# A change to a kernel

A Trainium2 kernel in raw Bass. Each change is traced through the code before it is run; then its result is given, and at the end why.

## The inputs

From the reference program:

~~~python
kernel_name = 'mk_xattn_ffn_d4_seqx_r8_7e9906'
~~~

The reference program's inputs, by name, type and shape:

~~~text
x: float32 [8, 128, 256]
ctx_2048: float32 [8, 128, 256]
L0_xattn_ln_w: float32 [256]
L0_xattn_ln_b: float32 [256]
L0_xattn_wq: float32 [2048, 256]
L0_xattn_wq_scale: float32 []
L0_xattn_q_in_scale: float32 [256]
L0_xattn_wqx: float32 [2048, 256]
L0_xattn_wqx_scale: float32 []
L0_xattn_qx_in_scale: float32 [256]
L0_xattn_wk: float32 [1024, 256]
L0_xattn_wk_scale: float32 []
L0_xattn_k_in_scale: float32 [256]
L0_xattn_wv: float32 [1024, 256]
L0_xattn_wv_scale: float32 []
L0_xattn_v_in_scale: float32 [256]
L0_xattn_w_kv_x: float32 [2048, 256]
L0_xattn_qln_w: float32 [128]
L0_xattn_qln_b: float32 [128]
L0_xattn_kln_w: float32 [128]
L0_xattn_kln_b: float32 [128]
L0_xattn_qxln_w: float32 [128]
L0_xattn_qxln_b: float32 [128]
L0_xattn_kxln_w: float32 [128]
L0_xattn_kxln_b: float32 [128]
L0_xattn_wproj: float32 [256, 4096]
L0_xattn_proj_w_scale: float32 []
L0_xattn_proj_in_scale: float32 []
L0_xattn_proj_smooth: float32 [4096]
L0_ffn_gate_weight: float32 [32, 256]
L0_ffn_gate_up_proj: float32 [32, 192, 256]
L0_ffn_down_proj: float32 [32, 256, 96]
L0_ffn_layer_alpha: float32 []
L1_xattn_q_w: float32 [256, 2048]
L1_xattn_q_b: float32 [2048]
L1_xattn_k_w: float32 [256, 2048]
L1_xattn_k_b: float32 [2048]
L1_xattn_v_w: float32 [256, 2048]
L1_xattn_v_b: float32 [2048]
L1_xattn_ki_w: float32 [256, 2048]
L1_xattn_ki_b: float32 [2048]
L1_xattn_vi_w: float32 [256, 2048]
L1_xattn_vi_b: float32 [2048]
L1_xattn_o_w: float32 [2048, 256]
L1_xattn_o_b: float32 [256]
L1_xattn_nq_s: float32 [2048]
L1_xattn_nkt_s: float32 [2048]
L1_xattn_nki_s: float32 [2048]
L1_ffn_Wr: float32 [256, 8]
L1_ffn_br: float32 [8]
L1_ffn_Wd: float32 [8, 256, 16]
L1_ffn_bd: float32 [8, 16]
L1_ffn_Wu: float32 [8, 16, 256]
L1_ffn_bu: float32 [8, 256]
L2_xattn_Wh: float32 [2, 128, 128]
L2_xattn_wg_w: float32 [256, 256]
L2_xattn_wo_w: float32 [256, 256]
L2_xattn_gn_gamma: float32 [256]
L2_xattn_gn_beta: float32 [256]
L2_ffn_w1: float32 [1024, 256]
L2_ffn_w2: float32 [256, 1024]
L3_xattn_Wq: float32 [256, 2048]
L3_xattn_Wk: float32 [256, 512]
L3_xattn_Wv: float32 [256, 512]
L3_xattn_Wo: float32 [2048, 256]
L3_xattn_q_norm_w: float32 [128]
L3_xattn_k_norm_w: float32 [128]
L3_ffn_gate_w: float32 [8, 256]
L3_ffn_w1: float32 [8, 256, 176]
L3_ffn_w2: float32 [8, 176, 256]
L3_ffn_w3: float32 [8, 256, 176]
L3_ffn_sw1: float32 [256, 176]
L3_ffn_sw2: float32 [176, 256]
L3_ffn_sw3: float32 [256, 176]
~~~

## The kernel

This version passes the check below. Parts that the changes do not touch are left out, as marked.

~~~python
from contextlib import ExitStack, contextmanager
import concourse.bass as bass
import numpy as np
from concourse import mybir
from concourse.alu_op_type import AluOpType as ALU
F32 = mybir.dt.float32
F32R = mybir.dt.float32r
BF16 = mybir.dt.bfloat16
U16 = mybir.dt.uint16
ACT = mybir.ActivationFunctionType
X = mybir.AxisListType.X
P = 128
TILES = 8
D = 256
KC = D // P
BANK = 512
HU = BANK // P
# ... lines 18 to 27 left out
    def sb(self, name, shape, dtype=F32):
        return self.ctx.enter_context(self.nc.sbuf_tensor(f"{self.phase}_{name}", [P] + list(shape), dtype))
    def bank(self, name):
        return self.ctx.enter_context(self.nc.psum_tensor(name, [P, BANK], F32))
    def sem(self, name):
        return self.nc.alloc_semaphore(name=name)
# ... lines 34 to 46 left out
def along(vec, n):
    return vec.unsqueeze(2).broadcast_to([P, vec.shape[1], n])
# ... lines 49 to 61 left out
    at, start = {}, 0
    for name, n in list(VECTORS.items()) + [(s, 1) for s in SCALARS]:
        at[name] = (start, n)
# ... lines 65 to 67 left out
class Resident:
    def __init__(self, mem):
        self.x = mem.sb("x", [TILES, D])
        self.ident = mem.sb("ident", [P])
        self.ones = mem.sb("ones", [P])
        self.minus_half = mem.sb("minus_half", [TILES])
        self.ident16 = mem.sb("ident16", [P], BF16)
        self.stats = mem.sb("token_stats", [TILES, 6])
        self.moments = mem.sb("token_moments", [TILES, 2])
        self.f_var = mem.sb("f_var", [TILES])
        self.f_rstd = mem.sb("f_rstd", [TILES])
        self.rank = mem.sb("rank", [32])
        self.cols = mem.sb("cols", [N_COLUMNS])
        self.first_xn_t = self.first_up = None
        self.first_up_loaded = mem.sem("first_up_loaded")
        self.first_up_made = mem.sem("first_up_made")
        self.wa = None
        self.wb = mem.sb("weights_b", [8192])
        self.banks = [mem.bank(f"bank{i}") for i in range(8)]
    def col(self, name, i=0, n=1):
        start = COLUMNS[name][0] + i
        return self.cols[:, start:start + n]
# ... lines 90 to 105 left out
def march(vts, steps, work):
    last = max(s for _, due in work for s in due)
    for g in range(vts * steps + last):
        for function, due in work:
            for k, s in enumerate(due):
                b, left = divmod(g - s, steps)
                if left == 0 and 0 <= b < vts:
                    function(b, k)
class Steady:
    def __init__(self, mem, name, per_tile, before=0):
        self.sem = mem.sem(name)
        self.per_tile, self.before = per_tile, before
    def at(self, b, count):
        return b * self.per_tile + count - self.before
    def wait(self, eng, value):
        if value > 0:
            eng.wait_ge(self.sem, value)
def layer0_attention(nc, top, res, w, before):
# ... lines 124 to 133 left out
    with phase_memory(nc, "l0a") as mem:
# ... lines 135 to 386 left out
        def _(v):
# ... lines 388 to 408 left out
            v.engine_nop().then_inc(scales_ready, 1)
            v.wait_ge(token_rstd_ready, 1)
            for t in range(TILES):
                v.tensor_scalar(rows[:, t, :], res.x[:, t, :], res.moments[:, t, 0:1], token_rstd[:, t:t + 1],
                                ALU.subtract, ALU.mult).then_inc(rows_ready, 1)
# ... lines 414 to 419 left out
            v.tensor_tensor(kx_heads, kx_heads, along(kx_mean[:].rearrange("p c h -> p (c h)"), P),
                            ALU.subtract).then_inc(kx_ready, 1)
            def centre(n):
# ... lines 423 to 437 left out
                for c in range(KC):
                    done = v.scalar_tensor_tensor(part[:, c, :, :], part[:, c, :, :], in_scale[:, which, c:c + 1],
                                                  along(w_mean[:, c, :], P), ALU.mult, ALU.subtract)
                done.then_inc(w_centred, 1)
            def low(n):
# ... lines 443 to 445 left out
                if kind == "v":
                    v.wait_ge(kv_loaded["v"], 32)
                    for c in range(KC):
                        done = v.scalar_tensor_tensor(wv[1][:, c, cols], raw_kv["v"][:, c, cols], in_scale[:, 3, c:c + 1],
                                                      wv[0][:, c, cols].bitcast(F32), ALU.mult, ALU.subtract)
                else:
                    parts, raw = (wq, raw_q) if kind == "q" else (wk, raw_kv["k"])
                    done = v.tensor_tensor(parts[1][:, :, cols], raw[:, :, cols], parts[0][:, :, cols].bitcast(F32),
                                           ALU.subtract)
                done.then_inc(w_low, 1)
# ... lines 456 to 480 left out
            def normalise(b, n):
                m = b * NN + n
                rstd_ready.wait(v, m + 1)
                turned.wait(v, m - 1)
                if n in (0, 1) and b == 0:
                    v.wait_ge(rows_turned, TILES)
                v.tensor_tensor(heads(norm_rows[:, m % 2, :]), heads(bank_of(b, NORMED[n])),
                                along(head_rstd[:, m % 2, :], P), ALU.mult).then_inc(norm_done.sem, 1)
# ... lines 489 to 501 left out
            def add_to_x(b, _):
# ... lines 503 to 508 left out
            def first_rows(k):
# ... lines 510 to 513 left out
                for t in (2 * k - 2, 2 * k - 1):
                    v.tensor_scalar(f_rows[:, t, :], res.x[:, t, :], res.moments[:, t, 0:1], f_rstd[:, t:t + 1],
                                    ALU.subtract, ALU.mult).then_inc(f_rows_ready, 1)
# ... lines 517 to 541 left out
        def _(act):
# ... lines 543 to 546 left out
            for t in range(TILES):
                act.wait_ge(rows_turned, t + 1)
                for c in range(KC):
                    done = act.activation(ln_t[:, c, t * P:(t + 1) * P], proj_bank[t % 2][:, c * P:(c + 1) * P],
                                          ACT.Identity, scale=res.col("L0_xattn_ln_w", c), bias=res.col("L0_xattn_ln_b", c))
                done.then_inc(ln_ready, 1)
            act.wait_ge(scales_ready, 1)
            def high(n):
                kind, u, core = chunk_kind(n)
                cols = slice(u * BANK, (u + 1) * BANK)
                if kind == "v":
                    act.wait_ge(kv_loaded["v"], 32)
                    for c in range(KC):
                        done = act.activation(wv[0][:, c, cols], raw_kv["v"][:, c, cols], ACT.Copy,
                                              scale=in_scale[:, 3, c:c + 1])
                else:
# ... lines 563 to 566 left out
                    done = act.activation(parts[0][:, :, cols], raw[:, :, cols], ACT.Copy)
                done.then_inc(w_high, 1)
            def out_high(p, a):
# ... lines 570 to 572 left out
                rows_of = slice(a * HU, (a + 1) * HU)
                act.activation(wp[0][:, rows_of, :], raw_p[:, rows_of, :], ACT.Copy).then_inc(p_high, 1)
# ... lines 575 to 579 left out
            def keep_values(b, n):
                projected.wait(act, projected.at(b, PLAIN[n] + 1))
                mixed.wait(act, mixed.at(b - 1, 2 * n + 2))
                act.activation(values[:, n, :], bank_of(b, PLAIN[n])[:], ACT.Copy).then_inc(values_done.sem, 1)
# ... lines 584 to 596 left out
            def exponentials(b, a):
# ... lines 598 to 601 left out
                for h in range(HU):
                    done = act.activation(probs[:, a % 2, h * P:(h + 1) * P], score_bank[:, h * P:(h + 1) * P],
                                          ACT.Exp, bias=neg_max[:, a, h:h + 1], accum_out=row_sum[:, a, h:h + 1])
                done.then_inc(exp_done.sem, 1)
            def keep_probs(b, a):
                probs_turned.wait(act, probs_turned.at(b, a + 1))
                mixed.wait(act, mixed.at(b, a))
                act.activation(probs_t[:], probs_bank[:], ACT.Copy).then_inc(probs_t_ready.sem, 1)
# ... lines 610 to 624 left out
            def scale_probs(b, a):
                inv_ready.wait(act, inv_ready.at(b, a + 1))
                for h in range(HU):
                    pr = probs[:, a % 2, h * P:(h + 1) * P]
                    done = act.activation(pr, pr, ACT.Copy, scale=row_inv[:, a, h:h + 1])
                done.then_inc(probs_ready.sem, 1)
# ... lines 631 to 643 left out
        def _(g):
# ... lines 645 to 647 left out
            def round_to(value, step, out, n, taken=None):
                g.drain()
                done = g.tensor_tensor(stepped[:, 0:n], value, step, ALU.add)
                if taken:
                    done.then_inc(taken, 1)
# ... lines 653 to 674 left out
            def out_low(p, a):
                g.wait_ge(p_high, p * NA + a + 1)
                rows_of = slice(a * HU, (a + 1) * HU)
                g.tensor_tensor(wp[1][:, rows_of, :], raw_p[:, rows_of, :], wp[0][:, rows_of, :].bitcast(F32),
                                ALU.subtract).then_inc(p_low, 1)
# ... lines 680 to 691 left out
class Gate:
    def __init__(self, mem, res, name, n, weights, norm, bank):
        self.res, self.n, self.weights, self.norm, self.bank = res, n, weights, norm, bank
# ... lines 695 to 697 left out
        self.row = [mem.sb(f"{name}_row{i}", [TILES]) for i in range(2)]
# ... lines 699 to 714 left out
    def softmax(self, v, bias=None):
# ... lines 716 to 728 left out
        self.share(v, self.probs[:], self.probs[:])
    def share(self, v, values, out, floor=None):
# ... lines 731 to 739 left out
    def first_largest(self, v, values, out, scratch):
        rank = self.res.rank[:, 0:self.n].unsqueeze(1).broadcast_to([P, TILES, self.n])
# ... lines 742 to 751 left out
    def top_two(self, v):
# ... lines 753 to 757 left out
        v.tensor_tensor(first, first, second, ALU.add)
        v.drain()
        v.tensor_tensor(scratch, first, self.probs[:], ALU.mult)
# ... lines 761 to 771 stand in the diff
    LOGITS, KEPT = [0, 11], [1, 11]
    SHIFT, SHARE, MEMBERS, SCALED, FALLBACK, ACTIVE, SPLIT = ([min(s + 1, 6), s + 12] for s in range(7))
    TURN_WEIGHTS = [8, 19]
    PAIRS = [9, 10]
    NEXT_ROWS, NEXT = [NCH + LAG + 3, NCH + LAG + 4], [NCH + LAG + 5, NCH + LAG + 6]
    LATE = 4
    def once(steps, function):
        def at_step(b, _):
            if b in steps:
                function(steps.index(b))
        return at_step
# ... lines 783 to 792 stand in the diff
        var = mem.sb("var", [LATE])
        rstd = mem.sb("rstd", [LATE])
        logits = mem.sb("logits", [4, E])
        probs = mem.sb("probs", [4, E])
# ... lines 797 to 803 stand in the diff
        rows_ready = mem.sem("l0f_rows_ready")
        rows_turned = mem.sem("l0f_rows_turned")
        xn_ready = mem.sem("l0f_xn_ready")
# ... lines 807 to 810 left out
        weight_ready = mem.sem("l0f_weight_ready")
        weight_turned = mem.sem("l0f_weight_turned")
        weight_t_ready = mem.sem("l0f_weight_t_ready")
# ... lines 814 to 820 stand in the diff
        next_var_ready = mem.sem("l0f_next_var_ready")
        next_rstd_ready = mem.sem("l0f_next_rstd_ready")
# ... lines 823 to 830 stand in the diff
        def _(sp):
            wide = E * 96 // PIECES
            for i in range(PIECES):
# ... lines 834 to 837 left out
        def _(pe):
            def turn_later(p):
                pe.wait_ge(rows_ready, 2 * p + 2)
                if p == 0:
                    pe.wait_ge(weight_t_ready, 1)
                else:
                    pe.wait_ge(xn_ready, 1)
                for i in range(2):
                    for c in range(KC):
                        at = (i * KC + c) * P
                        mm = pe.transpose(late_bank[:, at:at + P], rows[:, 2 * p + i, c * P:(c + 1) * P], res.ident[:])
                mm.then_inc(rows_turned, 1)
            def turn_next(p):
                pe.wait_ge(next_rows_ready, 2 * p + 2)
                if p == 0:
                    pe.wait_ge(weight_t_ready, 2)
                else:
                    pe.wait_ge(next_xn_ready, 1)
                for i in range(2):
                    for c in range(KC):
                        at = (i * KC + c) * P
                        mm = pe.transpose(late_bank[:, at:at + P], rows[:, 2 * p + i, c * P:(c + 1) * P], res.ident[:])
                mm.then_inc(next_turned, 1)
            def gate_logits(h):
# ... lines 862 to 865 left out
                for t in range(4):
                    for c in range(KC):
                        mm = pe.matmul(late_bank[:, t * E:(t + 1) * E], xn_t[h][:, c, t * P:(t + 1) * P],
                                       w_route[:, c, :], start=(c == 0), stop=(c == KC - 1))
                mm.then_inc(logits_made, 1)
# ... lines 871 to 878 stand in the diff
                if n < EARLY:
                    return
                if h == 1 and j == 0:
                    pe.wait_ge(xn_ready, 2)
                product_done.wait(pe, product_done.at(n - 2, 1))
                for bank, weights in ((gate_banks[n % 2], w_gate), (up_banks[n % 2], w_up)):
                    if weights is w_up and n < FIRST_UP:
                        weights = res.first_up
                    elif weights is w_up and h == 0 and (j == FIRST_UP or j % (NCH // PIECES) == 0):
                        pe.wait_ge(up_loaded[j // (NCH // PIECES)], 16)
                    for c in range(KC):
# ... lines 890 to 904 stand in the diff
                if n == 0:
                    pe.wait_ge(res.loaded["l0_e_down"], 16)
                if j == 0 and h > 0:
                    pe.wait_ge(x_done, 2 * h)
                for t in range(4):
                    mm = pe.matmul(down_banks[t // 2][:, (t % 2) * D:(t % 2 + 1) * D], hidden[:, n % 2, t * P:(t + 1) * P],
                                   w_down[:, j, :], start=(j == 0 and t % 2 == 0), stop=(j == NCH - 1),
# ... lines 912 to 918 stand in the diff
            pe.wait_ge(res.loaded["l1_w_k"], 16)
            for u in range(EARLY_KEYS):
                key_products(pe, res, bias.ctx_pairs[:, 0, :, :], u, res.banks[u]).then_inc(bias.keys_made, 1)
        @block.scalar
        def _(act):
            def keep_later(p):
                act.wait_ge(rows_turned, p + 1)
                act.activation(xn_t[1][:, :, 2 * p * P:2 * (p + 1) * P].rearrange("p c (i n) -> p i c n", i=2),
                               late_bank[:, :].rearrange("p (i c n) -> p i c n", i=2, c=KC), ACT.Copy)\
                   .then_inc(xn_ready, 1)
            def keep_next(p):
                act.wait_ge(next_turned, p + 1)
                act.activation(res.first_xn_t[:, :, 2 * p * P:2 * (p + 1) * P].rearrange("p c (i n) -> p i c n", i=2),
                               late_bank[:, :].rearrange("p (i c n) -> p i c n", i=2, c=KC), ACT.Copy)\
                   .then_inc(next_xn_ready, 1)
            def keep_logits(h):
                act.wait_ge(logits_made, h + 1)
                act.activation(logits[:].rearrange("p t e -> p (t e)"), late_bank[:, 0:4 * E], ACT.Copy)\
                   .then_inc(logits_kept, 1)
            def exponentials(h):
                act.wait_ge(shifted, h + 1)
# ... lines 940 to 947 stand in the diff
                up_made.wait(act, up_made.at(n - EARLY, 1))
                product_done.wait(act, product_done.at(n - 2, 1))
# ... lines 950 to 956 stand in the diff
                for t in tiles:
                    v.tensor_scalar(rows[:, t, :], res.x[:, LATE + t, :], res.moments[:, LATE + t, 0:1], rstd[:, t:t + 1],
                                    ALU.subtract, ALU.mult).then_inc(rows_ready, 1)
# ... lines 960 to 962 left out
            def normalise(values, out, floor=None):
                v.tensor_reduce(row[0][:], values, X, ALU.add)
                v.drain()
                if floor is not None:
                    v.tensor_scalar(row[0][:], row[0][:], floor, None, ALU.max)
                    v.drain()
                v.reciprocal(row[1][:], row[0][:])
                v.drain()
                v.tensor_tensor(out, values, along(row[1][:], E), ALU.mult)
                v.drain()
            def shift_logits(h):
# ... lines 974 to 976 left out
                v.tensor_tensor(logits[:], logits[:], along(row[0][:], E), ALU.add).then_inc(shifted, 1)
            def share_probs(h):
                v.wait_ge(exp_done, h + 1)
                normalise(probs[:], probs[:])
            def find_members(h):
# ... lines 982 to 989 left out
                v.tensor_tensor(share[:], probs[:], member[:], ALU.mult)
                v.drain()
            def find_active(h):
                normalise(share[:], share[:], 1e-12)
                v.tensor_scalar(scaled[:], share[:], res.col("L0_ffn_layer_alpha"), None, ALU.mult)
                v.drain()
                v.tensor_scalar(active[:], scaled[:], TAU, None, ALU.is_ge)
                v.drain()
                v.tensor_tensor(active[:], active[:], member[:], ALU.mult)
                v.drain()
            def find_largest(h):
                v.tensor_scalar(logits[:], member[:], 1.0, 1e30, ALU.subtract, ALU.mult)
# ... lines 1002 to 1006 left out
                v.tensor_tensor(scaled[:], scaled[:], along(row[0][:], E), ALU.is_equal)
# ... lines 1008 to 1010 left out
                v.scalar_tensor_tensor(member[:], scaled[:], 1.0, member[:], ALU.subtract, ALU.add)
                v.drain()
            def add_fallback(h):
                v.tensor_reduce(row[0][:], member[:], X, ALU.max)
                v.drain()
                v.tensor_tensor(logits[:], member[:], along(row[0][:], E), ALU.is_equal)
                v.drain()
                v.tensor_tensor(logits[:], logits[:], res.rank[:, 0:E].unsqueeze(1).broadcast_to([P, 4, E]), ALU.mult)
# ... lines 1019 to 1021 left out
                v.tensor_tensor(scaled[:], logits[:], along(row[1][:], E), ALU.is_equal)
                v.tensor_reduce(row[0][:], active[:], X, ALU.max)
                v.drain()
                v.tensor_scalar(row[1][:], row[0][:], -1.0, 1.0, ALU.mult, ALU.add)
                v.drain()
                v.tensor_tensor(scaled[:], scaled[:], along(row[1][:], E), ALU.mult)
# ... lines 1028 to 1054 stand in the diff
                for k in range(2):
                    xt = res.x[:, 4 * h + 2 * k:4 * h + 2 * k + 2, :].rearrange("p a n -> p (a n)")
                    v.tensor_tensor(xt, xt, down_banks[k][:], ALU.add).then_inc(x_done, 1)
                token_moments(v, res, res.x, [4 * h + t for t in range(4)])
                if h == 0:
                    v.tensor_scalar(var[:], res.moments[:, 0:LATE, 1], 1e-5, None, ALU.add).then_inc(next_var_ready, 1)
            def next_rows(p):
# ... lines 1062 to 1064 left out
                for t in (2 * p, 2 * p + 1):
                    v.tensor_scalar(rows[:, t, :], res.x[:, t, :], res.moments[:, t, 0:1], rstd[:, t:t + 1],
                                    ALU.subtract, ALU.mult).then_inc(next_rows_ready, 1)
            v.tensor_scalar(var[:], res.moments[:, LATE:, 1], 1e-5, None, ALU.add).then_inc(var_ready, 1)
            march(NF, 1, [(weigh, [LAG]), (multiply, [0]), (once(SHIFT, shift_logits), [0]),
# ... lines 1070 to 1080 stand in the diff
            g.wait_ge(rows_ready, LATE)
            g.tensor_tensor(rstd[:], var[:], res.minus_half[:, 0:LATE], ALU.pow).then_inc(next_rstd_ready, 1)
def key_products(pe, res, ctx_t, u, bank):
    for h in range(2):
# ... lines 1085 to 1088 left out
class BiasRows:
# ... lines 1090 to 1095 left out
    def load(self, sp, w):
        sp.dma_start(self.ctx_pairs[:], w["ctx_pairs"]).then_inc(self.ctx_loaded, 16)
        for k, name in (("v", "L1_xattn_vi_b"), ("o", "L1_xattn_o_b")):
            sp.dma_start(self.rows[k], w[name].broadcast_to([P, self.rows[k].shape[1]])).then_inc(self.loaded, 16)
def layer1_attention(nc, top, res, w, bias, before):
    EPS, PAIR = 1e-6, 2 * P
    PAIRS, GROUPS, NU, NA, HALF = TILES // 2, 4, 8, 8, 4 * P
# ... lines 1103 to 1111 left out
    RING = 3
# ... lines 1113 to 1126 left out
    with phase_memory(nc, "l1a") as mem:
# ... lines 1128 to 1200 left out
        def once(function):
            def in_first(p, k):
                if p == 0:
                    function(k)
            return in_first
# ... lines 1206 to 1213 left out
        def ring_count(kind, u=0):
# ... lines 1215 to 1217 left out
        def ring_bank(p, kind, u=0):
            return ring[ring_place(p, kind, u) % RING]
        def wait_ring_free(eng, p, kind, u=0):
# ... lines 1221 to 1401 left out
        def _(v):
# ... lines 1403 to 1407 left out
            def late_rows(k):
                v.wait_ge(late_rstd_ready, 1)
                for t in (2 * k, 2 * k + 1):
                    v.tensor_scalar(rows[:, t, :], res.x[:, LATE + t, :], res.moments[:, LATE + t, 0:1], late_rstd[:, t:t + 1],
                                    ALU.subtract, ALU.mult).then_inc(late_rows_ready, 1)
# ... lines 1413 to 1452 left out
            def normalise_keys(p, g):
# ... lines 1454 to 1456 left out
                for h in range(HU):
                    keys = kq_slot(k_t, p, g)[:, h, :]
                    done = v.scalar_tensor_tensor(keys, keys, norm_w[:, g * HU + h:g * HU + h + 1], k_spread,
                                                  ALU.mult, ALU.mult)
                done.then_inc(keys_normed.sem, 2)
# ... lines 1462 to 1509 left out
            def add_to_x(period, _):
# ... lines 1511 to 1540 left out
        def _(act):
# ... lines 1542 to 1562 left out
            def keep_spread(p, _):
                if p < PAIRS:
                    ring_made.wait(act, ring_made.at(p, ring_count("kb")))
                    keys_normed.wait(act, keys_normed.at(p, 0))
                    act.activation(k_spread, ring_bank(p, "kb")[:, 0:PAIR], ACT.Copy).then_inc(k_spread_ready.sem, 1)
# ... lines 1568 to 1574 left out
            def exponentials(period, j):
# ... lines 1576 to 1581 left out
                for h in range(HU):
                    done = act.activation(probs[:, j % 2, h * P:(h + 1) * P], score_bank[j % 2][:, h * P:(h + 1) * P],
                                          ACT.Exp, scale=q_scale[:, p % 2, tt:tt + 1], bias=exp_bias[:, j, h:h + 1],
                                          accum_out=row_sum[:, j, h:h + 1])
                done.then_inc(exp_done.sem, 1)
            def keep_probs(period, j):
# ... lines 1588 to 1592 left out
                act.activation(probs_t[:, j % 2, :], probs_bank[:], ACT.Copy).then_inc(probs_t_ready.sem, 1)
            def keep_mixed(period, j):
# ... lines 1595 to 1599 left out
                act.activation(mixed_t[:, j % 2, :], mix_bank[:], ACT.Copy).then_inc(mixed_t_ready.sem, 1)
# ... lines 1601 to 1611 left out
        def _(g):
            g.wait_ge(late_var_ready, 1)
            g.tensor_tensor(late_rstd[:], late_var[:], res.minus_half[:, 0:LATE], ALU.pow).then_inc(late_rstd_ready, 1)
            def add(kind, total, p, u):
# ... lines 1616 to 1619 left out
                if u == 0:
                    g.engine_nop().then_inc(added.sem, 1)
# ... lines 1622 to 1659 left out
def layer3(nc, top, res, w, out):
# ... lines 1661 to 1664 left out
    E, WIDTH, HALVES, HALF = 8, 176, 2, 4 * P
    TOTAL, PARTS = (E + 1) * WIDTH, 3 * (E + 1)
    CHUNKS = [(c, min(P, TOTAL - c)) for c in range(0, TOTAL, P)]
    NCH = len(CHUNKS)
    NF = HALVES * NCH
    FIRST_UP = TILES * STEPS - 1
    DOWN, DEEP = 7, 8
# ... lines 1672 to 1676 left out
    SHIFT, SHARE, FIRST, SECOND, SPLIT = [53, 72], [54, 73], [55, 73], [56, 74], [57, 74]
# ... lines 1678 to 1681 left out
    with phase_memory(nc, "l3a") as mem:
# ... lines 1683 to 1706 left out
        select = mem.sb("select", [TOTAL], BF16)
        weight = mem.sb("weight", [4, E + 1])
        weight_parts = mem.sb("weight_parts", [4, 3, E + 1], BF16)
        weight_t = mem.sb("weight_t", [TILES * P], BF16)
        silu = mem.sb("silu", [2, HALF])
        product = mem.sb("product", [2, HALF])
# ... lines 1713 to 1715 left out
        row = [mem.sb(f"gate_row{i}", [4]) for i in range(2)]
# ... lines 1717 to 1725 left out
        weight_ready = Steady(mem, "l3f_weight_ready", 1)
        weight_turned = Steady(mem, "l3f_weight_turned", 1)
        weight_t_ready = Steady(mem, "l3f_weight_t_ready", 1)
        select_in = mem.sem("l3f_select_in")
        up_made = Steady(mem, "l3f_up_made", 1)
        silu_done = Steady(mem, "l3f_silu_done", 1)
        spread = Steady(mem, "l3f_spread", 1)
        hidden_done = Steady(mem, "l3f_hidden_done", 1)
# ... lines 1734 to 1764 left out
        gate_banks, up_banks, spread_bank, late_bank, down_banks = \
            res.banks[0:2], res.banks[2:4], res.banks[4], res.banks[5], res.banks[6:8]
        hidden = [view(res.wa, start + i * HALF, HALF) for start in (16384, 22528) for i in range(DEEP // 2)]
# ... lines 1768 to 1779 left out
        def once(steps, function):
            def at_step(b, k):
                if b * STEPS + k in steps:
                    function(steps.index(b * STEPS + k))
            return at_step
# ... lines 1785 to 1795 left out
        def _(pe):
# ... lines 1797 to 1876 left out
            def turn_weights(h):
                weight_ready.wait(pe, weight_ready.at(h, 1))
# ... lines 1879 to 1882 left out
            def up_products(b, k):
# ... lines 1884 to 1897 left out
                hidden_done.wait(pe, hidden_done.at(n - 2, 1))
# ... lines 1899 to 1907 left out
            def spread_weights(b, k):
                n = chunk_at(b, k)
                if n is None:
                    return
                h, j = divmod(n, NCH)
                col, m = CHUNKS[j]
                if n == 0:
                    pe.wait_ge(select_in, 16)
                    exp_done.wait(pe, exp_done.at(TILES - 1, NA))
                if j == 0:
                    weight_t_ready.wait(pe, weight_t_ready.at(h, 1))
                hidden_done.wait(pe, hidden_done.at(n - 1, 1))
                pe.matmul(spread_bank[0:m, :], select[0:PARTS, col:col + m], weight_t[0:PARTS, h * HALF:(h + 1) * HALF],
                          start=True, stop=True).then_inc(spread.sem, 1)
            def down_products(b, k):
# ... lines 1923 to 1948 left out
        def _(v):
# ... lines 1950 to 1996 left out
            def add_to_x(b, _):
# ... lines 1998 to 2047 left out
            def split_weights(h):
                weight_turned.wait(v, weight_turned.at(h, 0))
                for k in range(3):
                    done = v.tensor_copy(weight_parts[:, :, k, :], weight[:])
                    if k < 2:
                        v.drain()
                        v.tensor_tensor(weight[:], weight[:], weight_parts[:, :, k, :], ALU.subtract)
                        v.drain()
                done.then_inc(weight_ready.sem, 1)
# ... lines 2057 to 2084 left out
        def _(act):
# ... lines 2086 to 2099 left out
            def exponentials(b, a):
# ... lines 2101 to 2103 left out
                for h in range(HU):
                    done = act.activation(probs[:, a % 2, h * P:(h + 1) * P], score_bank[a % 2][:, h * P:(h + 1) * P],
                                          ACT.Exp, scale=q_scale[:, a, h:h + 1], bias=exp_bias[:, a % 2, h:h + 1],
                                          accum_out=row_sum[:, a % 2, h:h + 1])
                done.then_inc(exp_done.sem, 1)
            def keep_probs(b, a):
                probs_turned.wait(act, probs_turned.at(b, a + 1))
                mixed.wait(act, mixed.at(b, a - 1))
                act.activation(probs_t[:, a % 2, :], probs_bank[:], ACT.Copy).then_inc(probs_t_ready.sem, 1)
            def keep_mixed(b, a):
                mixed.wait(act, mixed.at(b, a + 1))
                projected_out.wait(act, projected_out.at(b, a - 1))
                act.activation(mixed_t[:, a % 2, :], mix_bank[:], ACT.Copy).then_inc(mixed_t_ready.sem, 1)
            def keep_logits(h):
                logits_made.wait(act, logits_made.at(h, 1))
                act.activation(logits[:].rearrange("p t e -> p (t e)"), gate_bank(h)[:, D:D + 4 * E], ACT.Copy)                   .then_inc(logits_kept.sem, 1)
            def keep_weights(h):
                weight_turned.wait(act, weight_turned.at(h, 1))
                act.activation(weight_t[0:PARTS, h * HALF:(h + 1) * HALF], gate_bank(h)[:, D:BANK].bitcast(BF16)[0:PARTS, :],
                               ACT.Copy).then_inc(weight_t_ready.sem, 1)
            def keep_f_xn(t):
                f_rows_turned.wait(act, f_rows_turned.at(t, 1))
                act.activation(f_xn_t[:, :, t * P:(t + 1) * P], f_bank(t)[:, 0:D].rearrange("p (c n) -> p c n", c=KC),
                               ACT.Copy).then_inc(f_xn_ready.sem, 1)
# ... lines 2128 to 2130 left out
            def silu_of(b, k):
# ... lines 2132 to 2136 left out
                hidden_done.wait(act, hidden_done.at(n - 2, 1))
                act.activation(silu[0:m, n % 2, :], gate_banks[n % 2][0:m, :], ACT.Silu).then_inc(silu_done.sem, 1)
# ... lines 2139 to 2145 left out
        def _(g):
# ... lines 2147 to 2169 left out
            g.dma_start(select[0:PARTS, :], w["l3f_select"]).then_inc(select_in, 16)
# ... lines 2171 to 2176 left out
        self.res = res
# ... lines 2178 to 2213 left out
def layer1_adapters_to_layer2(nc, top, res, w, ternary, loads, late_loads):
    E, ANNEALED = 8, 3.0 * (1.0 - 1 / 625)
# ... lines 2216 to 2218 left out
    HALVES, HALF, PAIRS, WIDE = 2, 4 * P, TILES // 2, 2 * P
    with phase_memory(nc, "mid") as mem:
        f_xn_t, f_rows, k_t = view(res.wb, 0, KC, TILES * P), res.f_rows, res.l2_keys
        relu, hidden, weight_t = (view(res.wb, start, HALVES, HALF) for start in (5120, 2048, 3072))
        squares = res.wa[:, 8192:10240]
        rows, xn_t = view(res.wa, 16384, TILES, D), view(res.wa, 22528, KC, TILES * P)
        select = mem.sb("select", [P])
# ... lines 2226 to 2268 left out
        weight_ready = mem.sem("mid_weight_ready")
        weight_turned = mem.sem("mid_weight_turned")
        weight_t_ready = mem.sem("mid_weight_t_ready")
        down_made = mem.sem("mid_down_made")
        relu_done = mem.sem("mid_relu_done")
        spread = mem.sem("mid_spread")
        hidden_done = mem.sem("mid_hidden_done")
# ... lines 2276 to 2316 left out
        pair_banks, wide_banks, small_bank, up_banks, score_bank = \
# ... lines 2318 to 2328 left out
        def _(sp):
            sp.dma_start(select[:], w["l1f_select"]).then_inc(small_in, 16)
            sp.dma_start(up_bias[:], w["l1_f_bu"]).then_inc(small_in, 16)
            sp.dma_start(route_bias[:], w["L1_ffn_br"].broadcast_to([P, E])).then_inc(small_in, 16)
# ... lines 2333 to 2342 left out
        def _(pe):
# ... lines 2344 to 2384 left out
            def turn_weights():
                pe.wait_ge(weight_ready, 1)
# ... lines 2387 to 2391 left out
            def spread_weights(h):
                pe.wait_ge(weight_t_ready, h + 1)
                pe.matmul(pair_banks[h][:], select[:], weight_t[:, h, :], start=True, stop=True).then_inc(spread, 1)
            def up(p):
                h = p // 2
                pe.wait_ge(hidden_done, h + 1)
# ... lines 2398 to 2405 left out
            def turn_rows(p):
                pe.wait_ge(rows_ready, p + 1)
                if p < 2:
                    pe.wait_ge(hidden_done, 2)
# ... lines 2410 to 2581 left out
        def _(act):
            def pair_home(out, p):
                return out[:, :, p * WIDE:(p + 1) * WIDE].rearrange("p c (i n) -> p i c n", i=2)
            for p in range(PAIRS):
                act.wait_ge(f_turned, p + 1)
                act.activation(pair_home(f_xn_t, p), pair_view(pair_banks[p % 2]), ACT.Copy).then_inc(f_xn_ready, 1)
            def keep_values(n):
                h, half = value_parts[n]
                act.wait_ge(values_made, n + 1)
                act.activation(values[:, h, half * HALF:(half + 1) * HALF], up_banks[n % 2][:], ACT.Copy).then_inc(values_kept, 1)
# ... lines 2592 to 2595 left out
            for h in range(HALVES):
                act.wait_ge(weight_turned, h + 1)
                act.wait_ge(cleared, 1)
                act.activation(weight_t[0:E, h, :], pair_banks[h][0:E, :], ACT.Copy).then_inc(weight_t_ready, 1)
            ternary.sum_squares(act, squares)
            def keep_rows(p):
                act.wait_ge(rows_turned, p + 1)
                act.activation(pair_home(xn_t, p), pair_view(pair_banks[p % 2]), ACT.Copy).then_inc(xn_ready, 1)
            def keep_queries(p):
                act.wait_ge(q_made, p + 1)
                act.activation(q_t[:, :, p * WIDE:(p + 1) * WIDE],
                               wide_banks[p % 2][:, :].rearrange("p (h n) -> p h n", h=2), ACT.Copy).then_inc(q_kept, 1)
# ... lines 2608 to 2611 left out
            def norm_mix(p):
                act.wait_ge(rstd_ready, p + 1)
                for i in range(2):
                    t = 2 * p + i
                    done = act.activation(mixed[:, t, :], mix_banks[p][:, i * D:(i + 1) * D], ACT.Identity,
                                          bias=offset[:, t:t + 1], scale=rstd[:, t:t + 1])
                done.then_inc(mix_normed, 1)
            def shift(p):
# ... lines 2620 to 2622 left out
                for c in range(KC):
                    done = act.activation(gated_t[:, p % 2, c, :], turn_banks[p % 2][:, c * WIDE:(c + 1) * WIDE], ACT.Identity,
                                          bias=res.col("L2_xattn_gn_beta", c), scale=res.col("L2_xattn_gn_gamma", c))
                done.then_inc(shifted, 1)
            def keep_in(p):
# ... lines 2628 to 2630 left out
                act.activation(in_t[:, p % 2, :, :].rearrange("p i n -> p (i n)"), in_bank[:, :].bitcast(BF16)[:, 0:2 * D],
                               ACT.Copy).then_inc(in_t_ready, 1)
            def gelu(t):
# ... lines 2634 to 2637 left out
                for n in range(2):
                    done = act.activation(act_rows[t % 4][:, n * BANK:(n + 1) * BANK], mix_banks[2 * (t % 2) + n][:], ACT.Gelu,
                                          scale=in_scale[:, t:t + 1])
                done.then_inc(gelu_done, 1)
# ... lines 2642 to 2645 left out
            def keep_act(t):
# ... lines 2647 to 2649 left out
                act.activation(act_t[:, t % 2, :], act_bank[:, :].bitcast(BF16), ACT.Copy).then_inc(act_t_ready, 1)
# ... lines 2651 to 2685 left out
        def _(v):
            def row_pair(out, scale, p):
                for t in (2 * p, 2 * p + 1):
                    done = v.tensor_scalar(out[:, t, :], res.x[:, t, :], res.moments[:, t, 0:1], scale[:, t:t + 1],
                                           ALU.subtract, ALU.mult)
                return done
            def add_pair(p):
                v.wait_ge(up_made, p + 1)
                xt = res.x[:, 2 * p:2 * p + 2, :].rearrange("p a n -> p (a n)")
                v.tensor_tensor(xt, xt, up_banks[p % 2][:], ALU.add).then_inc(f_x_done, 1)
# ... lines 2696 to 2709 left out
            v.engine_nop().then_inc(weight_ready, 1)
            for h in range(HALVES):
                v.wait_ge(relu_done, h + 1)
                v.wait_ge(spread, h + 1)
                v.tensor_tensor(hidden[:, h, :], relu[:, h, :], pair_banks[h][:], ALU.mult).then_inc(hidden_done, 1)
# ... lines 2715 to 2724 left out
            v.engine_nop().then_inc(weights_rounded, 1)
# ... lines 2726 to 2749 left out
            def add_to_x(p):
# ... lines 2751 to 2756 left out
            def round_in(p):
# ... lines 2758 to 2773 left out
                v.tensor_scalar(in_q[:, p % 2, :, :], in_round[:], ROUND_INT, 127.0, ALU.subtract, ALU.min).then_inc(in_q_ready, 1)
# ... lines 2775 to 2783 left out
            def finish_act(t):
# ... lines 2785 to 2788 left out
                v.tensor_scalar(act_q[:, t % 2, :], a, ROUND_INT, 127.0, ALU.subtract, ALU.min).then_inc(act_q_ready, 1)
# ... lines 2790 to 2816 left out
        def _(g):
# ... lines 2818 to 2820 left out
            g.memset(weight_t.rearrange("p h n -> p (h n)"), 0.0).then_inc(cleared, 1)
# ... lines 2822 to 2863 left out
        res = Resident(top)
        res.loaded = {n: top.sem(n + "_loaded") for n in PLACES}
        res.place = {}
        place_all(res, "b")
        res.first_xn_t, res.first_up = view(res.wb, 6400, KC, 4 * P), view(res.wb, 7424, KC, FIRST_UP * P)
# ... lines 2869 to 2873 left out
        res.wa = top.sb("weights_a", [24576])
        place_all(res, "a")
        res.l2_keys, res.f_rows = view(res.wb, 6144, 2, TILES * P), view(res.wa, 10240, TILES, D)
        res.l3_keys, res.l3_values = view(res.wa, 12288, TILES, BANK), view(res.wa, 18432, TILES, BANK)
# ... lines 2878 to 2903 left out
def selector(n, width):
    return np.tile(np.repeat(np.eye(n, dtype=np.float32), width, axis=1), (3, 1))
def lay_out(i):
    a = {}
    a["x"] = i["x"].transpose(1, 0, 2)
    a["ident"] = np.eye(P, dtype=np.float32)
    a["rank"] = np.broadcast_to(np.arange(32, 0, -1, dtype=np.float32), (P, 32))
    a["ctx_t"] = i["ctx_2048"].reshape(TILES, P, KC, P).transpose(0, 3, 2, 1)
    a["columns"] = np.concatenate([i[n].reshape(-1, P).T for n in VECTORS]
                                  + [np.broadcast_to(i[n].reshape(1, 1), (P, 1)) for n in SCALARS], axis=1)
# ... lines 2914 to 2920 left out
    a["l0_w_proj"], a["l0_w_proj_x"] = proj[:, :16], proj[:, 16:]
    gate_up = i["L0_ffn_gate_up_proj"]
    a["l0_e_gate"] = by_partition(gate_up[:, :96].reshape(-1, D).T)
    a["l0_e_up"] = by_partition(gate_up[:, 96:].reshape(-1, D).T)
    a["l0_e_down"] = by_partition(i["L0_ffn_down_proj"].transpose(0, 2, 1).reshape(-1, D))
    a["l0_route"] = by_partition(i["L0_ffn_gate_weight"].T)
    a["l0f_select"] = selector(32, 96)
    a["l1_w_q"] = by_partition(i["L1_xattn_q_w"])
    a["l1_w_k"] = by_partition(i["L1_xattn_ki_w"])
    a["l1_w_v"] = by_partition(i["L1_xattn_vi_w"])
    a["l1_w_o"] = by_partition(i["L1_xattn_o_w"])
    for row in ("L1_xattn_vi_b", "L1_xattn_o_b", "L1_ffn_br"):
        a[row] = i[row].reshape(1, -1)
# ... lines 2934 to 2954 left out
    a["l3f_select"] = selector(9, 176)
# ... lines 2956 to 2963 left out
def kernel(**inputs):
# ... lines 2965 to 2968 left out
    w = {n: nc.dram_tensor("in_" + n, a.shape, mybir.dt.from_np(a.dtype), kind="ExternalInput").ap()
# ... lines 2970 to 2974 left out
~~~

## The check

Each version is built for the chip and then run in the instruction-level simulator with its race detector on. The run must end, and the outputs must be finite and agree with the reference within bounds. A version can fail by a data race, a semaphore race, a deadlock, NaN or inf, wrong values, a read of memory that it has not written, or a refusal by the build. The simulator fills memory that was never written with NaN and refuses most reads of bytes that still belong to an earlier tile.

## Change 1, to the kernel above

~~~diff
--- before.py
+++ after.py
@@ -761,11 +761,12 @@
         v.drain()
         return scratch
 def layer0_experts(nc, top, res, w, bias, before):
-    E, NCH, PARTS = 32, 24, 96
+    E, NCH, INTER = 32, 24, 96
     HALVES, HALF = 2, 4 * P
     NF = HALVES * NCH
-    LAG = 8
+    LAG = 9
     DEEP = LAG + 1
+    RING = 4
     PIECES = 4
     TAU = 0.05
     ROWS = [2, 3]
@@ -783,10 +784,9 @@
     with phase_memory(nc, "l0f") as mem:
         xn_t = [res.first_xn_t, mem.sb("xn_t", [KC, HALF])]
         rows = mem.sb("rows", [LATE, D])
-        select = mem.sb("select", [E * 96], BF16)
         weight = mem.sb("weight", [4, E])
-        weight_parts = mem.sb("weight_parts", [4, 3, E], BF16)
-        weight_t = mem.sb("weight_t", [TILES * P], BF16)
+        weight_t = mem.sb("weight_t", [TILES * P])
+        spread = mem.sb("spread", [RING, HALF])
         silu = mem.sb("silu", [2, HALF])
         product = mem.sb("product", [DEEP, HALF])
         hidden = mem.sb("hidden", [2, HALF])
@@ -797,7 +797,6 @@
         member, share, scaled, active = (mem.sb("gate_" + n, [4, E]) for n in ("member", "share", "scaled", "active"))
         row = [mem.sb(f"gate_row{i}", [4]) for i in range(2)]
         top8 = mem.sb("gate_top8", [4, 8])
-        select_in = mem.sem("l0f_select_in")
         up_loaded = [mem.sem(f"l0f_up_loaded{i}") for i in range(PIECES)]
         var_ready = mem.sem("l0f_var_ready")
         rstd_ready = mem.sem("l0f_rstd_ready")
@@ -814,7 +813,7 @@
         up_made = Steady(mem, "l0f_up_made", 1)
         silu_done = Steady(mem, "l0f_silu_done", 1)
         product_done = Steady(mem, "l0f_product_done", 1)
-        spread = Steady(mem, "l0f_spread", 1)
+        spread_in = [mem.sem(f"l0f_spread_in{i}") for i in range(RING)]
         hidden_done = Steady(mem, "l0f_hidden_done", 1)
         down_made = Steady(mem, "l0f_down_made", 1)
         x_done = mem.sem("l0f_x_done")
@@ -823,8 +822,7 @@
         next_rows_ready = mem.sem("l0f_next_rows_ready")
         next_turned = mem.sem("l0f_next_turned")
         next_xn_ready = mem.sem("l0f_next_xn_ready")
-        gate_banks, up_banks, spread_bank, late_bank, down_banks = \
-            res.banks[0:2], res.banks[2:4], res.banks[4], res.banks[5], res.banks[6:8]
+        gate_banks, up_banks, late_bank, down_banks = res.banks[0:2], res.banks[2:4], res.banks[5], res.banks[6:8]
         w_gate, w_up, w_down, w_route = (res.place["l0_" + k] for k in ("e_gate", "e_up", "e_down", "route"))
         block = mem.ctx.enter_context(nc.Block())
         @block.sync
@@ -871,8 +869,7 @@
             def turn_weights(h):
                 pe.wait_ge(weight_ready, h + 1)
                 for t in range(4):
-                    mm = pe.transpose(late_bank[:, :].bitcast(BF16)[0:PARTS, t * P:(t + 1) * P],
-                                      weight_parts[:, t, :, :].rearrange("p a e -> p (a e)"), res.ident16[:])
+                    mm = pe.transpose(late_bank[0:E, t * P:(t + 1) * P], weight[:, t, :], res.ident[:])
                 mm.then_inc(weight_turned, 1)
             def up_products(n, _):
                 h, j = divmod(n, NCH)
@@ -890,15 +887,6 @@
                         mm = pe.matmul(bank[:], weights[:, c, j * P:(j + 1) * P], xn_t[h][:, c, :],
                                        start=(c == 0), stop=(c == KC - 1))
                 mm.then_inc(up_made.sem, 1)
-            def spread_weights(n, _):
-                h, j = divmod(n, NCH)
-                if n == 0:
-                    pe.wait_ge(select_in, 16)
-                if j == 0:
-                    pe.wait_ge(weight_t_ready, h + 1)
-                hidden_done.wait(pe, hidden_done.at(n - 1, 1))
-                pe.matmul(spread_bank[:], select[0:PARTS, j * P:(j + 1) * P], weight_t[0:PARTS, h * HALF:(h + 1) * HALF],
-                          start=True, stop=True).then_inc(spread.sem, 1)
             def down_products(n, _):
                 h, j = divmod(n, NCH)
                 hidden_done.wait(pe, hidden_done.at(n, 1))
@@ -912,7 +900,7 @@
                                    skip_group_check=True)
                 mm.then_inc(down_made.sem, 1)
             march(NF, 1, [(once(LOGITS, gate_logits), [0]), (up_products, [0]), (once(TURN_WEIGHTS, turn_weights), [0]),
-                          (once(PAIRS, turn_later), [0]), (spread_weights, [LAG]), (down_products, [LAG + 1]),
+                          (once(PAIRS, turn_later), [0]), (down_products, [LAG + 1]),
                           (once(NEXT, turn_next), [0])])
             product_done.wait(pe, product_done.at(NF - 1, 1))
             pe.wait_ge(bias.ctx_loaded, 16)
@@ -940,8 +928,20 @@
                 act.activation(probs[:], logits[:], ACT.Exp).then_inc(exp_done, 1)
             def keep_weights(h):
                 act.wait_ge(weight_turned, h + 1)
-                act.activation(weight_t[0:PARTS, h * HALF:(h + 1) * HALF], late_bank[:, :].bitcast(BF16)[0:PARTS, 0:HALF],
-                               ACT.Copy).then_inc(weight_t_ready, 1)
+                act.activation(weight_t[0:E, h * HALF:(h + 1) * HALF], late_bank[0:E, :], ACT.Copy)\
+                   .then_inc(weight_t_ready, 1)
+            def spread_weights(n, _):
+                h, j = divmod(n, NCH)
+                act.wait_ge(weight_t_ready, h + 1)
+                hidden_done.wait(act, hidden_done.at(n - RING, 1))
+                row = j * P
+                while row < (j + 1) * P:
+                    e = row // INTER
+                    rows_of = min((e + 1) * INTER, (j + 1) * P) - row
+                    act.dma_start(spread[row - j * P:row - j * P + rows_of, n % RING, :],
+                                  weight_t[e:e + 1, h * HALF:(h + 1) * HALF].broadcast_to([rows_of, HALF]))\
+                       .then_inc(spread_in[n % RING], 16)
+                    row += rows_of
             def silu_of(n, _):
                 if n < EARLY:
                     act.wait_ge(res.first_up_made, 2 * n + 2)
@@ -950,7 +950,7 @@
                 act.activation(silu[:, n % 2, :], gate_banks[n % 2][:], ACT.Silu).then_inc(silu_done.sem, 1)
             march(NF, 1, [(silu_of, [0]), (once(KEPT, keep_logits), [0]), (once(SHIFT, exponentials), [0]),
                           (once(TURN_WEIGHTS, keep_weights), [0]), (once(PAIRS, keep_later), [0]),
-                          (once(NEXT, keep_next), [0])])
+                          (spread_weights, [LAG - 1]), (once(NEXT, keep_next), [0])])
         @block.vector
         def _(v):
             def token_rows(tiles):
@@ -1028,27 +1028,21 @@
                 v.drain()
                 v.tensor_tensor(active[:], active[:], scaled[:], ALU.add)
                 v.drain()
-            def split_weights(h):
-                v.tensor_tensor(active[:], active[:], share[:], ALU.mult)
-                v.drain()
-                normalise(active[:], weight[:], 1e-12)
+            def finish_weights(h):
                 if h > 0:
                     v.wait_ge(weight_turned, h)
-                for k in range(3):
-                    done = v.tensor_copy(weight_parts[:, :, k, :], weight[:])
-                    if k < 2:
-                        v.drain()
-                        v.tensor_tensor(weight[:], weight[:], weight_parts[:, :, k, :], ALU.subtract)
-                        v.drain()
-                done.then_inc(weight_ready, 1)
+                v.tensor_tensor(active[:], active[:], share[:], ALU.mult)
+                v.drain()
+                normalise(active[:], weight[:], 1e-12)
+                v.engine_nop().then_inc(weight_ready, 1)
             def multiply(n, _):
                 silu_done.wait(v, silu_done.at(n, 1))
                 v.tensor_tensor(product[:, n % DEEP, :], silu[:, n % 2, :], up_banks[n % 2][:], ALU.mult)\
                  .then_inc(product_done.sem, 1)
             def weigh(n, _):
-                spread.wait(v, spread.at(n, 1))
+                v.wait_ge(spread_in[n % RING], 32 * (n // RING + 1))
                 down_made.wait(v, down_made.at(n - 2, 1))
-                v.tensor_tensor(hidden[:, n % 2, :], product[:, n % DEEP, :], spread_bank[:], ALU.mult)\
+                v.tensor_tensor(hidden[:, n % 2, :], product[:, n % DEEP, :], spread[:, n % RING, :], ALU.mult)\
                  .then_inc(hidden_done.sem, 1)
             def add_to_x(h):
                 down_made.wait(v, down_made.at((h + 1) * NCH - 1, 1))
@@ -1070,11 +1064,10 @@
                           (once(ROWS, later_rows), [0]), (once(SHARE, share_probs), [0]),
                           (once(MEMBERS, find_members), [0]), (once(SCALED, find_active), [0]),
                           (once(FALLBACK, find_largest), [0]), (once(ACTIVE, add_fallback), [0]),
-                          (once(SPLIT, split_weights), [0]), (once([NCH - 1, NF - 1], add_to_x), [LAG + 1]),
+                          (once(SPLIT, finish_weights), [0]), (once([NCH - 1, NF - 1], add_to_x), [LAG + 1]),
                           (once(NEXT_ROWS, next_rows), [0])])
         @block.gpsimd
         def _(g):
-            g.dma_start(select[0:PARTS, :], w["l0f_select"]).then_inc(select_in, 16)
             g.wait_ge(var_ready, 1)
             g.tensor_tensor(rstd[:], var[:], res.minus_half[:, 0:LATE], ALU.pow).then_inc(rstd_ready, 1)
             g.wait_ge(next_var_ready, 1)
~~~

### Trace

1. The hunks, in order.
 - Constants: `PARTS` goes, `INTER = 96` and `RING = 4` appear. `LAG` goes from 8 to 9, so `DEEP` goes from 9 to 10.
 - Buffers: `select` and `weight_parts` go, `weight_t` becomes fp32 [1024], `spread` fp32 [4, 512] is new, `product` gains a slot.
 - Semaphores: `select_in` and the Steady `spread` go; four `spread_in` appear. `spread_bank` (bank 4) goes.
 - PE: `turn_weights` transposes fp32 `weight` into `late_bank[0:E, ...]`; PE `spread_weights` goes.
 - ACT: `keep_weights` copies 32 partitions × 512; a new `spread_weights` issues DMAs at lag `LAG - 1`.
 - DVE: `finish_weights` replaces `split_weights`; `weigh` waits on `spread_in` and reads SBUF.
 - GpSimd: the `select` load goes.

2. Names. Do printed lines still use what was removed? `PARTS`, `select`, `weight_parts` and `spread_bank` appear in `layer0_experts` only in lines the diff removes or rewrites; the `layer3` uses are its own locals. `wide = E * 96 // PIECES` uses no removed name. The wait `pe.wait_ge(select_in, 16)` goes together with its DMA. Some lines of the function are left out.

3. Space. Removed: 6144 + 768 + 2048 = 8960 bytes. Added: weight_t 4096, spread 8192, one product slot 2048, together 14336. Growth is 5376 bytes per partition. The printed large residents are x 8192, wb 32768 and wa 98304, about 139 KB; the phase needs xn_t 4096, rows 4096, weight 512, weight_t 4096, spread 8192, silu 4096, product 20480, hidden 4096 and about 3.3 KB of gate buffers, some 53 KB. That is near 194 KB of roughly 208 KiB (212992 bytes), before the `BiasRows` buffers, whose sizes are left out. The total cannot be formed; a residual risk remains.

4. Transposes. `weight[:, t, :]` is [128, 32] fp32, so the output is [32, 128] fp32 at columns t·128, and four of them fill 512 columns, exactly 2 KiB of bank 5. Input, identity and output are all fp32. The Trainium skill's PSUM page says transposes write the input dtype, and packed transposes in one bank are fine because nothing accumulates. Does the now wider write hit live data? `gate_logits(0)` at step 0 has been copied out by `keep_logits`, since the weights derive from those logits. At step 9 `turn_later(0)` does `pe.wait_ge(weight_t_ready, 1)`, after the copy. For h=1 at step 19 the same chain holds, and `turn_next(0)` waits for 2. No overlap.

5. `finish_weights`. For h=1, `v.wait_ge(weight_turned, h)` stands before `normalise(active[:], weight[:], 1e-12)`, so `weight` is not overwritten while PE reads it. `normalise` ends in `v.drain()`, and only then does `v.engine_nop().then_inc(weight_ready, 1)` fire. The final write has left the pipe by then, and an `ENGINE_NOP` reaches the engine rather than staying in the sequencer. The one write to `weight` and the one increment per half agree with PE's `h + 1`.

6. DMA pieces. For j=0: row 0, e=0, 96 rows to partitions 0..95; row 96, e=1, 32 rows to 96..127. For j=1: rows 128..191 from e=1 (64), 192..255 from e=2 (64). For j=2: 256..287 from e=2 (32), 288..383 from e=3 (96). The pattern repeats every 384 rows; j=23 starts at 2944: e=30 gives 32 rows, e=31 gives 96. Always two DMAs, hence 32 per chunk. The old selector's column r belongs to expert r//96, so the values agree, now without the three-way split. All 128 partitions of a slot are written, and source rows 0..31 are those that `keep_weights` wrote.

7. Is the source legal? `weight_t[e:e+1, ...]` broadcast to 96 partitions has step 0 in dim 0. The rule of exactly one row per partition step binds compute operands; this is a DMA, and the DMA page says a source may repeat while a destination must not. The destination names each element once. Source and destination are both fp32 SBUF, so the ACT queue needs no cast. The skill does not state this particular SBUF form separately, so a little doubt stays.

8. DMA source ordering. `act.activation(weight_t[0:E, ...])` increments `weight_t_ready` on completion, and the same engine waits `weight_t_ready >= h + 1` before issuing. Issue order is not relied upon. The write of half 1 at step 19 touches columns 512..1023, while chunks 0..23 read columns 0..511. No race.

9. Ring counts. Slot 0: n=0 waits 32, n=4 waits 64, n=44 waits 32·12=384; 24 DMAs × 16 = 384. Could increments of chunk n+4 satisfy the wait of chunk n? The DMA for n+4 first waits `hidden_done.at(n, 1)` = n+1, which comes after `weigh(n)` has consumed its full 32. Two DMAs share one semaphore, which the DMA page warns about, but the wait asks for the sum of both. That wait also orders the overwrite behind the DVE read, and the older slot write behind the new one. No semaphore race and no data race.

10. Deadlock, ACT order. At step 8: `silu_of(8)`, `keep_weights(0)`, then `spread_weights(0)`, whose wait on `weight_t_ready` follows the copy. PE's step 8 `turn_weights` needs `weight_ready` from DVE step 6; DVE step 6 needs nothing from ACT beyond step 6. At DVE step 9, `weigh(0)` precedes `multiply(9)` and needs only ACT step 8. Middle trip, ACT step 32, n=24: it needs `hidden_done` 21, from `weigh(20)` at DVE step 29. Last: n=47 at ACT step 55 needs `weigh(43)`, DVE step 52. No cycle.

11. The longer lag. `product` slot n%10 is read at step n+9 and rewritten at n+10, later on the same engine. `hidden`: `weigh(n)` at n+9 needs `down(n-2)` at PE step n+8. `add_to_x(0)` runs at DVE step 33, after `weigh(24)`, which needs only `down(22)`; it waits for `down(23)` at PE step 33, and that needs `weigh(23)` from DVE step 32. `down(24)` at PE step 34 waits `x_done` 2. `NEXT_ROWS` becomes 36, 37 and `NEXT` 38, 39, all below NF=48, so `once` still fires. PE step 38 needs rows from DVE step 36, which needs ACT step 35. Closed.

12. DVE operands. `spread[:, n % RING, :]` and `product` both start at partition 0 in SBUF, so they lie in one quadrant, and the former PSUM input is gone. Bank 4 merely loses a user; any later writer has fewer conflicts.

13. Weighing. No ordering or arithmetic fault was found. The riskiest new access is the DMA refill of `spread[..., n % RING, :]`, closed by `hidden_done.wait(act, hidden_done.at(n - RING, 1))` with the 32-per-chunk wait in `weigh`. What remains is the SBUF total with unseen buffers and builder acceptance of a partition-broadcast SBUF source. The forecast is a pass, with a build refusal the likeliest alternative.

Verdict before the run: it passes the check (chance of passing: 77 in 100).

### Result

The version was refused by the build.

~~~text
ValueError: Cannot broadcast partition dimension for SBTensorHandle or PSumTensorHandle
  line 910, in layer0_experts: @block.scalar
  line 951, in _: march(NF, 1, [(silu_of, [0]), (once(KEPT, keep_logits), [0]), (once(SHIFT, exponentials), [0]),
  line 113, in march: function(b, k)
  line 942, in spread_weights: weight_t[e:e + 1, h * HALF:(h + 1) * HALF].broadcast_to([rows_of, HALF]))\
~~~

## Trying a fix

The build says that the partition dimension of an SBUF or PSUM tensor handle cannot be broadcast. In ACT's `spread_weights` the change asks for this: `weight_t[e:e + 1, ...]` has one partition and `.broadcast_to([rows_of, HALF])` stretches dim 0 to 96 rows at the first chunk. Line 942 is that source; lines 951, 113 and 910 are only its callers. Step 7 weighed this source by the DMA's rules, but the refusal comes earlier, when the access pattern is made. A repair has to supply a source whose leading dimension may repeat. `BiasRows.load` does so from DRAM, and its source passes. Each half of `weight_t` can therefore be stored once in a DRAM tensor, with a completion wait before the replicating reads. One DMA per destination row would also do, but takes 128 per chunk. Other printed row broadcasts read DRAM inputs.

~~~diff
--- before.py
+++ after.py
@@ -815,4 +815,6 @@
         product_done = Steady(mem, "l0f_product_done", 1)
         spread_in = [mem.sem(f"l0f_spread_in{i}") for i in range(RING)]
+        weight_stored = mem.sem("l0f_weight_stored")
+        weight_rows = nc.dram_tensor("l0f_weight_rows", [HALVES, E, HALF], F32, kind="Internal").ap()
         hidden_done = Steady(mem, "l0f_hidden_done", 1)
         down_made = Steady(mem, "l0f_down_made", 1)
@@ -933,5 +935,8 @@
             def spread_weights(n, _):
                 h, j = divmod(n, NCH)
-                act.wait_ge(weight_t_ready, h + 1)
+                if j == 0:
+                    act.wait_ge(weight_t_ready, h + 1)
+                    act.dma_start(weight_rows[h, :, :], weight_t[0:E, h * HALF:(h + 1) * HALF]).then_inc(weight_stored, 16)
+                    act.wait_ge(weight_stored, 16 * (h + 1))
                 hidden_done.wait(act, hidden_done.at(n - RING, 1))
                 row = j * P
@@ -940,5 +945,5 @@
                     rows_of = min((e + 1) * INTER, (j + 1) * P) - row
                     act.dma_start(spread[row - j * P:row - j * P + rows_of, n % RING, :],
-                                  weight_t[e:e + 1, h * HALF:(h + 1) * HALF].broadcast_to([rows_of, HALF]))\
+                                  weight_rows[h, e:e + 1, :].broadcast_to([rows_of, HALF]))\
                        .then_inc(spread_in[n % RING], 16)
                     row += rows_of
~~~

The repeated row now comes from DRAM, the form that `BiasRows.load` uses. Each half is stored after `weight_t_ready`, and ACT waits for 16 and then 32 before any read of it; the halves use disjoint DRAM blocks. The ring still gets 32 per chunk. SBUF does not grow, and the failing build had passed this phase's allocations. New risks are one more semaphore, the `Internal` kind of DRAM tensor, and a later fault that the refusal hid. Chance of passing: 79 in 100.

The patched version failed with a data race.

~~~text
RaceCondition: Single-core race (core 0)
WRITE(l0f_product) without proper synchronization with prior op READ(l0f_product) which is DVE instruction #904, but this WRITE is only synchronized with DVE instructions through #903.
Prior Instruction I-8886 : DVE TensorTensor wait:S[l0f_spread_in0]>=32 out=[dt.float32@l0f_hidden_set:[[1024, 128], [1, 512]]] in=[dt.float32@l0f_product_set:[[5120, 128], [1, 512]], dt.float32@l0f_spread_set:[[2048, 128], [1, 512]]] op=AluOpType.mult  update:S[l0f_hidden_done]++1
Current Instruction I-8892 : DVE TensorTensor wait:S[l0f_silu_done]>=11 out=[dt.float32@l0f_product_set:[[5120, 128], [1, 512]]] in=[dt.float32@l0f_silu_set:[[1024, 128], [1, 512]], dt.float32@bank2_set:[[512, 128], [1, 512]]] op=AluOpType.mult  update:S[l0f_product_done]++1
~~~

### A second try, on top of the first

The first refusal is gone, and a race that it hid now shows. Instruction I-8886 is `weigh(0)` at DVE step 9, which reads `product` slot 0; I-8892 is `multiply(10)`, which rewrites it, since `DEEP` is 10. Its wait for `silu_done` 11 leads back through `silu_of(10)` only to `product_done` 9, that of `multiply(8)`, issued before `weigh(0)`. Before the change, `weigh(n + 1)` waited for a PE product that itself waited for `hidden_done` n + 1, so each rewrite was covered. The change moved the spreading to DMAs that wait only for `hidden_done` of chunk n - 4, and the cover went with PE's `spread_weights`. Step 11 wrongly took order on one engine for enough. The rewrite has to wait for the read's completion. A wait for `hidden_done` of chunk n - `DEEP` in `multiply` states that directly; another slot would take space.

~~~diff
--- before.py
+++ after.py
@@ -1043,4 +1043,5 @@
             def multiply(n, _):
                 silu_done.wait(v, silu_done.at(n, 1))
+                hidden_done.wait(v, hidden_done.at(n - DEEP, 1))
                 v.tensor_tensor(product[:, n % DEEP, :], silu[:, n % 2, :], up_banks[n % 2][:], ALU.mult)\
                  .then_inc(product_done.sem, 1)
~~~

`multiply(10)` now waits for `hidden_done` 1, which `weigh(0)` gives, and every later rewrite likewise waits for the read ten chunks back. That `weigh` stands one step earlier on the same engine, so no cycle arises, and no memory is added. `hidden` and `silu` keep their waits on `down_made` and `product_done`, and `spread` its own on `hidden_done`. Another order that the removed PE wait gave, in left-out lines, remains the main risk. Chance of passing: 84 in 100.

The patched version passed the check.

The run confirms both repairs together (not run on a chip): the patch cures both faults for the check. It keeps the DMA spreading, but sends the weights through DRAM and holds ACT at each half's store; `multiply` gains one wait. The second cause says the DMAs "wait only for `hidden_done`". At `j == 0` ACT also waits for `weight_t_ready` and `weight_stored`, though neither follows a `weigh` late enough. The first cause says that a repair "has to supply a source whose leading dimension may repeat"; one DMA per destination row, which it names itself, needs no repeat.

## Why change 1 failed

Two rules decide the case. The builder, by its own message, does not broadcast dim 0 of an SBUF handle; before the change, PE's selector product spread the weights and no such handle was asked for.

The race detector does not take program order on DVE as completion: a slot's rewrite needs a wait chain that reaches the read, or an explicit drain between the two. The chain used to run from `hidden_done` through PE's `spread_weights` and the `spread` semaphore back into the next `weigh`.

On a chip. The build refuses this version, so no program exists and nothing reaches a chip.

The trace in hindsight. Step 7 asked "Is the source legal?" and answered from the DMA page's remark that a source may repeat. That does not say that the builder makes a broadcast over an SBUF handle's dim 0. Step 13 named "builder acceptance of a partition-broadcast SBUF source", so the right place was seen but weighed as a pass.

The printed code gave a sign. A DRAM row is stretched over partitions in `w[name].broadcast_to([P, self.rows[k].shape[1]])`, while an SBUF broadcast keeps dim 0 at P, as in `vec.unsqueeze(2).broadcast_to([P, vec.shape[1], n])`.

Step 11 closed `product` with "later on the same engine", and step 13 found no ordering fault; the second run showed one. Step 1 had listed that PE's `spread_weights` goes, but no step asked which other buffers its `hidden_done` wait had ordered.

Step 9 says the wait puts "the older slot write behind the new one"; the older write comes first. Its 32-per-chunk count stands in the patched version, which passed.

Step 11 also understates one need: DVE step 36 runs `multiply(36)` before `next_rows`, and its `silu_done` wait needs ACT step 36, not only step 35. The order still closes.

To carry over. When a change makes a DMA source by `broadcast_to`, check which memory the handle is in and whether dim 0 grows: this builder refuses it for an SBUF or PSUM handle and accepts a DRAM row. When a change removes a wait, list every buffer whose reuse rested on it, and check that a wait chain still leads from its last use to each rewrite or, where both are compute instructions on the same engine, that an explicit drain stands between them; add a wait where neither does.
